# A change to a kernel

A Trainium2 kernel in raw Bass. Each change is traced through the code before it is run; then its result is given, and at the end why.

## The inputs

The reference program's inputs, by name, type and shape:

~~~text
x: float32 [128, 64, 128]
ctx_1024: float32 [128, 64, 128]
mask_BxS2_ff1: float32 [128, 64]
mask_BxS2_bk0: bool [128, 64]
g_xattn: float32 [4]
g_ffn: float32 [4]
L0_xattn_Wq: float32 [1024, 128]
L0_xattn_Wk: float32 [256, 128]
L0_xattn_Wv: float32 [256, 128]
L0_xattn_Wo: float32 [128, 1024]
L0_ffn_W_qkv: float32 [128, 384]
L0_ffn_b_qkv: float32 [384]
L0_ffn_W_gate: float32 [128, 8]
L0_ffn_b_gate: float32 [8]
L0_ffn_W_experts: float32 [8, 128, 128]
L0_ffn_b_experts: float32 [8, 128]
L1_xattn_Wq: float32 [128, 128]
L1_xattn_bq: float32 [128]
L1_xattn_Wk: float32 [128, 128]
L1_xattn_bk: float32 [128]
L1_xattn_Wv: float32 [128, 128]
L1_xattn_bv: float32 [128]
L1_xattn_Wo: float32 [128, 128]
L1_xattn_bo: float32 [128]
L1_ffn_sg: float32 [352, 128]
L1_ffn_su: float32 [352, 128]
L1_ffn_sd: float32 [128, 352]
L1_ffn_rg: float32 [7, 352, 128]
L1_ffn_ru: float32 [7, 352, 128]
L1_ffn_rd: float32 [7, 128, 352]
L1_ffn_wr: float32 [7, 128]
L1_ffn_rb: float32 [7]
L2_xattn_rms_scale: float32 [128]
L2_xattn_q_w: float32 [4, 128, 32]
L2_xattn_kv_w: float32 [2, 1, 128, 32]
L2_xattn_out_w: float32 [4, 32, 128]
L2_ffn_Wr: float32 [128, 8]
L2_ffn_br: float32 [8]
L2_ffn_W1: float32 [8, 128, 512]
L2_ffn_W2: float32 [8, 512, 128]
L3_xattn_Wq: float32 [128, 1024]
L3_xattn_Wk: float32 [128, 1024]
L3_xattn_Wv: float32 [128, 1024]
L3_xattn_Wo: float32 [1024, 128]
L3_ffn_W_r: float32 [128, 128]
L3_ffn_W_k: float32 [128, 128]
L3_ffn_W_v: float32 [128, 128]
L3_ffn_mu_r: float32 [128]
L3_ffn_mu_k: float32 [128]
~~~

## The kernel

This version passes the check below. Parts that the changes do not touch are left out, as marked.

~~~python
# ... lines 1 to 3 stand in the diff
ALU = mybir.AluOpType
ACT = mybir.ActivationFunctionType
F32 = mybir.dt.float32
F32R = mybir.dt.float32r
U8 = mybir.dt.uint8
U32 = mybir.dt.uint32
BF16 = mybir.dt.bfloat16
AX_X = mybir.AxisListType.X
P = 128
B, S, D = 128, 64, 128
NT = B * S // P
GT = 256
TPG = GT // P
BPG = GT // S
NG = B * S // GT
PAIRS = NG // 2
LN_EPS = 1e-5
RMS_EPS = 1e-6
F32_MIN = -3.4028234663852886e38
E_F32 = 2.718281828459045
MASK_FILL = -2.3819763e38
I_FF, E_FF1 = 352, 7
FFN2, E_FF2 = 512, 8
E_FF0 = 8
ROPE_D = 32
CREDIT = 64
SMALL = [
    ("gates", 8), ("ident", 128),
    ("l0x_wq", 1024), ("l0x_wk", 256), ("l0x_wv", 256), ("l0x_wo", 1024),
# ... lines 33 to 42 left out
SMALL_AT, _n = {}, 0
for _name, _w in SMALL:
    SMALL_AT[_name] = (_n, _n + _w)
    _n += _w
SMALL_W = _n
LATE_AT = SMALL_AT["l0x_wq"][0]
FIRST_W = SMALL_AT["l0x_wo"][1]
LATE = ["l3x_wq", "l3x_wk", "l3x_wv", "l3x_wo"]
for _i, _name in enumerate(LATE):
    SMALL_AT[_name] = (LATE_AT + 1024 * _i, LATE_AT + 1024 * (_i + 1))
assert LATE_AT + 1024 * len(LATE) <= SMALL_AT["l1x_wq"][0]
# ... lines 54 to 63 left out
class Layer:
    def __init__(self, n, name, order, uses, body_banks, heads=0, scale=1.0, cross=False,
# ... lines 66 to 68 left out
        self.heads, self.scale, self.cross = heads, scale, cross
# ... lines 70 to 76 left out
    def use(self, item):
        return (self.front if item in self.front else self.body).index(item)
# ... lines 79 to 114 left out
        self.layer, self.pair, self.par = layer, pair, par
# ... lines 116 to 125 left out
        self.sem, self.per, self.base, n = sem, per, {}, self.credit
        for layer in layers:
# ... lines 128 to 131 left out
        per = self.per[g.layer.name]
# ... lines 133 to 136 left out
        self.sems, self.per, self.base, n = sems, per, {}, self.credit
        for layer in layers:
# ... lines 139 to 143 left out
        per = self.per[g.layer.name]
# ... lines 145 to 150 left out
    def bank(self, g, u):
        return self.slots[(g.par * self.uses + u) % len(self.slots)]
# ... lines 153 to 156 left out
def build(nc, x_in, ctx_in, ctxT_in, mask1_in, mask2_in, small_in, late_in, w1_in, w2_in, out):
    layers = make_layers()
    L0X, L0F, L1X, L1F, L2X, L2F, L3X, L3F = layers
    base = {b: CREDIT for b in range(8)}
    bank_base = []
    for layer in layers:
        bank_base.append(dict(base))
        layer.front_ring = Ring((4, 5), len(layer.front), dict(base))
        layer.body_ring = Ring(layer.body_banks, len(layer.body), dict(base))
        rings = [layer.front_ring, layer.body_ring]
        if layer.heads:
# ... lines 168 to 173 left out
    ctx = ExitStack()
    with ctx:
        def sb(name, shape, dt=F32):
            return ctx.enter_context(nc.sbuf_tensor(name, shape, dt))
        def step(name, **per):
            return Step(ctx.enter_context(nc.semaphore(name)), layers, per)
        def dma_step(name, **per):
            return DmaStep([ctx.enter_context(nc.semaphore(f"{name}{i}")) for i in range(2)], layers, per)
        ps = ctx.enter_context(nc.psum_tensor("ps", [P, 8, 512], F32))
# ... lines 183 to 216 left out
        with ExitStack() as shared:
            def sb_shared(name, shape):
                return shared.enter_context(nc.sbuf_tensor(name, shape, F32))
            arena_b = sb_shared("arena_b", [P, 8192])
            arena_a = sb_shared("arena_a", [P, 8192])
            probs = sb_shared("probs", [P, 2, TPG, 16 * S])
            pT = sb_shared("pT", [P, TPG, 8, P])
            oT = sb_shared("oT", [P, TPG, 8, P])
# ... lines 225 to 253 left out
        def w(name):
            a, b = SMALL_AT[name]
            return small[:, a:b]
        filled = [ctx.enter_context(nc.semaphore(f"filled{b}")) for b in range(8)]
        drained = [ctx.enter_context(nc.semaphore(f"drained{b}")) for b in range(8)]
# ... lines 259 to 276 left out
        s_rexp = step("s_rexp", l0f=1, l1f=1)
        s_acc = step("s_acc", l0f=12)
        s_act = step("s_act", l1f=24)
        s_mix = step("s_mix", l3f=6)
        s_relu = step("s_relu", l3f=1)
        s_upd = step("s_upd", l0f=2, l1x=2, l1f=1, l3f=1)
        s_xlo = step("s_xlo", l1f=1)
        s_rank = step("s_rank", l0f=1, l1f=1)
        s_res = step("s_res", l3x=2)
        def sem(name):
            return ctx.enter_context(nc.semaphore(name))
        m_iota, m_const, m_self = sem("m_iota"), sem("m_const"), sem("m_self")
        m_veps, m_rstd, m_xn, m_xt, m_xtev = sem("m_veps"), sem("m_rstd"), sem("m_xn"), sem("m_xt"), sem("m_xtev")
        m_logit, m_gin, m_top, m_exp = sem("m_logit"), sem("m_gin"), sem("m_top"), sem("m_exp")
        m_back = sem("m_back")
        m_got = [sem(f"m_got{i}") for i in range(2)]
        m_pick, m_count, m_place, m_scat, m_table = sem("m_pick"), sem("m_count"), sem("m_place"), sem("m_scat"), sem("m_table")
        m_x = [sem(f"m_x{i}") for i in range(XG)]
        m_w = [sem(f"m_w{i}") for i in range(4)]
        m_y = [sem(f"m_y{i}") for i in range(2)]
        m_tx, m_xhi, m_xlo, m_up, m_act = sem("m_tx"), sem("m_xhi"), sem("m_xlo"), sem("m_up"), sem("m_act")
# ... lines 298 to 303 stand in the diff
        s_m1 = ctx.enter_context(nc.semaphore("s_m1"))
        s_m2 = ctx.enter_context(nc.semaphore("s_m2"))
        s_w1 = ctx.enter_context(nc.semaphore("s_w1"))
        s_hi = ctx.enter_context(nc.semaphore("s_hi"))
        s_lo = ctx.enter_context(nc.semaphore("s_lo"))
        s_late = ctx.enter_context(nc.semaphore("s_late"))
        s_w2 = ctx.enter_context(nc.semaphore("s_w2"))
        s_const = ctx.enter_context(nc.semaphore("s_const"))
        s_zero = ctx.enter_context(nc.semaphore("s_zero"))
        s_tanh = ctx.enter_context(nc.semaphore("s_tanh"))
        s_mask = ctx.enter_context(nc.semaphore("s_mask"))
        s_onemu = ctx.enter_context(nc.semaphore("s_onemu"))
        s_scale = ctx.enter_context(nc.semaphore("s_scale"))
        s_out = ctx.enter_context(nc.semaphore("s_out"))
        s_ready = ctx.enter_context(nc.semaphore("s_ready"))
# ... lines 319 to 324 stand in the diff
            nc2 = 2 if layer is L0X else 8
            arena = arena_a[:, par * 4096:par * 4096 + BPG * nc2 * S]
            return arena.rearrange("p (b c k) -> p b c k", b=BPG, k=S)
        def k_spread(par):
            return arena_a[:, par * 4096:(par + 1) * 4096].rearrange("p (h t) -> p h t", h=16)
        def k_rope(par):
            return arena_b[:, par * 1024:(par + 1) * 1024].rearrange("p (b n) -> p b n", b=BPG)
        def v_small(par):
            return vsmall[:, par, :].rearrange("p (b c e) -> p b c e", b=BPG, e=16)
        def v_rope(par):
            return vsmall[:, par, 0:BPG * 64].rearrange("p (b e) -> p b e", b=BPG)
        def w1_expert(e):
            return w("l1f_shared") if e == 0 else w1_sb[:, (e - 1) * EXPERT1:e * EXPERT1]
        UP1, UP2 = 2 * I_FF, FFN2
        def as_r(ap):
            return ap.bitcast(F32R)
        def up_full(layer, e):
            return w1_expert(e)[:, 0:UP1] if layer is L1F else w2_sb[:, e * EXPERT2:e * EXPERT2 + UP2]
        def up_hi(layer, e):
            if layer is L1F:
                return parts_a[:, e * UP1:(e + 1) * UP1]
# ... lines 346 to 352 left out
        w1_sb = arena_b
        w2_sb = arena_a
        xT_chunk = qT[:, :, 0:4, :].rearrange("p a c t -> p a (c t)")
        xn_all = arena_b[:, :].rearrange("p (n d) -> p n d", d=D)
        def up_pair(e):
            return parts_b[:, bass.ds(e, 2 * UP2)]
        def mask_staged():
            return arena_b[:, 0:NT * S].rearrange("p (n k) -> p n k", k=S)
        def silu_buf(k):
            return kT[:, k % 2, :]
        def bank(b, n=512):
            return ps[:, b, 0:n]
# ... lines 365 to 381 left out
                for i in range(-2, first):
                    iteration(Group(layer, 0, 0).ahead(i))
                if layer is unrolled:
                    for i in range(first, NG - last):
                        iteration(Group(layer, 0, 0).ahead(i))
                    continue
                count = (NG - 2 - first) // 2
                with eng.Fori(0, count) as pair:
                    at = Group(layer, pair, 0).ahead(first)
                    iteration(at, whole=True)
                    iteration(at.ahead(1), whole=True)
                for i in range(first + 2 * count, NG - last):
                    iteration(Group(layer, 0, 0).ahead(i))
        block = ctx.enter_context(nc.Block())
        @block.sync
        def _(sp):
            for s in filled + drained:
                sp.sem_inc(s, CREDIT)
            for s in steps:
                sp.sem_inc(s.sem, s.credit)
            for s in (s_ctx, s_kspread):
# ... lines 403 to 411 stand in the diff
            out_v = out.rearrange("b s d -> (b s) d").rearrange("(n p) d -> p n d", p=P)
            sp.wait_ge(s_const, 3)
            spare = scr[E_FF2 * REGION:ROWS, :].rearrange("(p r) d -> p r d", p=P)
            for i in range(SPARE):
                a, b = 8 * i, min(8 * i + 8, 2 * TILES2)
                sp.dma_start(spare[:, a:b, :],
                             vsmall[:, :, :].rearrange("p a n -> p (a n)")[:, 0:(b - a) * D]
                             .rearrange("p (r d) -> p r d", d=D)).then_inc(m_spare, 16)
            def load_mask(dst, src, sem, n0, n1):
                src_v = src.rearrange("(n b) k -> b n k", b=2)
                for b in range(2):
                    sp.dma_start(dst[b * S:(b + 1) * S, :, :],
                                 src_v[b, n0:n1, :].partition_broadcast(S)).then_inc(sem, 16)
            def start(layer):
                if layer is L0F:
                    sp.wait_ge(s_zero, 2)
                    for b in L0X.body_banks:
                        sp.wait_ge(drained[b], bank_base[1][b])
                    load_mask(mask_staged(), mask1_in, s_m1, 0, NT)
                if layer is L1F:
                    for b in L1X.body_banks:
# ... lines 433 to 458 left out
                row = sp.value_load(table[0:1, 0, i:i + 1], min_val=0, max_val=ROWS - GT)
                sp.dma_start(xg[:, i % XG, :, :],
                             scr[bass.ds(row, GT), :].rearrange("(t p) d -> p t d", p=P)).then_inc(m_x[i % XG], 16)
            def load_weights(i):
                if i >= 4:
                    sp.wait_ge(m_up, 2 * (i - 4) + 2)
                e = sp.value_load(table[0:1, 1, i:i + 1], min_val=0, max_val=EXPERT2 * (E_FF2 - 1))
                sp.dma_start(wbuf[:, i % 4, :], up_pair(e)).then_inc(m_w[i % 4], 16)
            def store_tile(i):
                sp.wait_ge(m_out, i + 1)
                sp.dma_start(scr_y[i * GT:(i + 1) * GT, :].rearrange("(t p) d -> p t d", p=P),
                             acc[:, i % 2, :, :]).then_inc(m_y[i % 2], 16)
            def experts():
                sp.wait_ge(m_total, 1)
                sp.wait_ge(m_zero, 1)
                for e in range(E_FF2):
                    end = sp.value_load(ends[0:1, e:e + 1], min_val=0, max_val=E_FF2 * REGION - GT)
                    sp.dma_start(scr[bass.ds(end, GT), :].rearrange("(t p) d -> p t d", p=P),
                                 acc[:, 0, :, :]).then_inc(m_pad, 16)
                sp.wait_ge(m_pad, 16 * E_FF2)
                sp.wait_ge(m_spare, 16 * SPARE)
# ... lines 480 to 485 stand in the diff
                load_weights(1)
                load_weights(2)
                for i in range(TILES2):
                    if i + 2 < TILES2:
                        load_tile(i + 2)
                    if i + 3 < TILES2:
                        load_weights(i + 3)
                    if i >= 2:
                        store_tile(i - 2)
                store_tile(TILES2 - 2)
                store_tile(TILES2 - 1)
            traverse(sp, do, start, experts)
            sp.wait_ge(s_out, 16 * NG)
        @block.gpsimd
        def _(pool):
            pool.memset(neghalf[:, :], -0.5).then_inc(s_const, 1)
            pool.memset(e_base[:, :], E_F32).then_inc(s_const, 1)
            pool.memset(vsmall[:, :, :], 0.0).then_inc(s_const, 1)
            pool.iota(iota_d, [[1, P]], base=0, channel_multiplier=-1,
                      allow_small_or_imprecise_dtypes=True).then_inc(m_iota, 1)
            pool.iota(ebase[:, :], [[REGION, 8]], base=0, channel_multiplier=0,
# ... lines 507 to 512 left out
            def start(layer):
                if layer is L0F:
                    for b in L0X.body_banks:
                        pool.wait_ge(drained[b], bank_base[1][b])
                    pool.memset(arena_a[:, 0:4096], 0.0).then_inc(s_zero, 1)
                if layer is L2X:
                    for b in L1F.body_banks:
                        pool.wait_ge(drained[b], bank_base[4][b])
                    pool.memset(arena_b[:, 0:2048], 0.0).then_inc(s_zero, 1)
# ... lines 522 to 563 left out
            def do(layer, item, g):
# ... lines 565 to 576 left out
                    pool.tensor_tensor(route[:, 1, 0:n], e_base[:, 0:n], route[:, 0, 0:n],
                                       ALU.pow).then_inc(s_rexp.sem, 1)
                if item[0] == "N":
                    t, nh = item[1], layer.heads
                    pool.wait_ge(s_rv.sem, s_rv.after(g, t))
                    pr = probs[:, g.par, t, 0:nh * S].rearrange("p (h k) -> p h k", k=S)
                    pool.tensor_tensor(pr, pr, rv[:, t, 0:nh].unsqueeze(2).to_broadcast([P, nh, S]),
                                       ALU.mult).then_inc(s_probs.sem, 1)
            traverse(pool, do, start, dispatch, unrolled=L3X)
        @block.tensor
        def _(pe):
            def take(ring, g, u):
                b = ring.bank(g, u)
                pe.wait_ge(drained[b], ring.count(g, u) - 1)
                return b
            def wait_drained(ring, g, u):
                pe.wait_ge(drained[ring.bank(g, u)], ring.count(g, u))
            def last_uses(layer, kinds):
                return [v for v, item in enumerate(layer.front) if item[0] in kinds][-2:]
            def mm(o, lhsT, rhs, start=True, stop=True):
                return nc.tensor.matmul(o, lhsT, rhs, start=start, stop=stop, skip_group_check=True)
# ... lines 598 to 603 stand in the diff
                if layer is L1F:
                    pe.wait_ge(s_w1, 16)
                if layer is L2F:
                    for b in range(8):
                        pe.wait_ge(drained[b], bank_base[5][b])
# ... lines 609 to 614 stand in the diff
                u = layer.use(item)
                kind, j = item[0:2]
                xT = xcT[:, g.par, 0:GT]
                cT = xcT[:, g.par, GT:2 * GT]
                if u == 1:
                    wait_drained(ring, g, 0)
                if kind == "E":
                    i = item[2]
                    b = take(ring, g, u)
                    mm(bank(b), xT[:, j * P:(j + 1) * P],
                       w("l0f_we")[:, i * 512:(i + 1) * 512]).then_inc(filled[b], 1)
                    return
                b = take(ring, g, u)
                o = bank(b)
                if kind == "F":
                    for t in range(TPG):
                        pe.wait_ge(s_xn.sem, s_xn.after(g, t))
                        last = nc.tensor.transpose(o[:, t * P:(t + 1) * P], xn[:, g.par, t, :], ident)
                    if layer is L2X:
                        for t in range(TPG):
                            pe.wait_ge(s_xn.sem, s_xn.after(g, 2 + t))
                            last = nc.tensor.transpose(o[:, GT + t * P:GT + (t + 1) * P], ctxn[:, g.par, t, :], ident)
                    last.then_inc(filled[b], 1)
# ... lines 638 to 640 left out
                if kind == "Q" and layer is not L2X:
                    for i in range(2):
                        c = 2 * j + i
                        last = mm(o[:, i * GT:(i + 1) * GT], w(layer.name + "_wq")[:, c * P:(c + 1) * P], xT)
                elif kind == "K" and layer is not L2X:
                    for i in range(2):
                        c = 2 * j + i
                        last = mm(o[:, i * GT:(i + 1) * GT], w(layer.name + "_wk")[:, c * P:(c + 1) * P], cT)
                elif kind == "Q" or kind == "K":
                    ww = w("l2x_wq") if kind == "Q" else w("l2x_wk")
                    for i in range(2):
                        last = mm(o[:, i * GT:(i + 1) * GT], ww[:, i * P:(i + 1) * P], xT if kind == "Q" else cT)
                elif kind == "QK":
                    mm(o[:, 0:GT], w(layer.name + "_wq"), xT)
                    last = mm(o[:, GT:2 * GT], w(layer.name + "_wk"), cT if layer.cross else xT)
                elif kind == "V":
                    src = cT if layer.cross else xT
                    wv = w(layer.name + "_wv")
                    seqs = [j] if layer is L3X else range(BPG)
                    n = {"l3x": 512, "l0x": 128, "l0f": 64, "l1x": 64, "l2x": 32}[layer.name]
                    for i, q in enumerate(seqs):
                        for half in range(2):
                            ww = wv if layer is L2X else wv[:, half * n:(half + 1) * n]
                            last = mm(o[half * S:(half + 1) * S, i * n:(i + 1) * n],
                                      src[:, q * S:(q + 1) * S], ww)
                elif kind == "G":
                    ne = layer.experts
                    for t in range(TPG):
                        last = mm(o[:, t * ne:(t + 1) * ne], xT[:, t * P:(t + 1) * P], w(layer.name + "_wg"))
                elif kind == "C":
                    pe.wait_ge(s_route.sem, s_route.after(g, 8))
                    for t in range(TPG):
                        last = nc.tensor.transpose(o[0:8, t * P:(t + 1) * P], comb[:, g.par, t, :], ident)
                elif kind == "Z":
                    wait_drained(ring, g, layer.use(("C", 0)))
                    last = mm(o[:, 0:D], combT[0:8, g.par, j * P:(j + 1) * P], w("l0f_be")[0:8, :])
                last.then_inc(filled[b], 1)
            def heads_times_values(layer, g, t, u, ut):
                ring = layer.body_ring
                for j in range(2):
# ... lines 681 to 703 stand in the diff
                if kind in ("L", "M", "H", "P", "N"):
                    return
                if item in layer.front:
                    front(layer, item, g)
                    return
                u = layer.use(item) if kind != "S" else None
                xT = xcT[:, g.par, 0:GT]
                if kind == "S":
                    t = item[1]
                    b = take(layer.score_ring, g, t)
                    o = score_bank(b)
                    if t == 0:
                        for v in last_uses(layer, ("Q", "K", "QK")):
                            wait_drained(fr, g, v)
                        if layer in (L0F, L1X):
                            pe.wait_ge(s_kspread.sem(g), s_kspread.all(g))
                    if layer in (L0F, L1X):
                        pe.sem_inc(s_ready, 1)
                        for half in range(2):
                            for hb in range(2):
                                rows = slice(half * S, (half + 1) * S)
                                last = mm(o[hb * S:(hb + 1) * S, half * 512:(half + 1) * 512],
                                          qT[rows, g.par, 0, t * P + hb * S:t * P + (hb + 1) * S],
                                          k_spread(g.par)[rows, 8 * half:8 * half + 8,
                                                          t * P + hb * S:t * P + (hb + 1) * S])
                    if layer is L2X:
                        for hb in range(2):
                            last = mm(o[hb * S:(hb + 1) * S, 0:4 * S],
                                      qT[:, g.par, 0, t * P + hb * S:t * P + (hb + 1) * S],
                                      k_rope(g.par)[:, 2 * t + hb, :])
                    if layer in (L0X, L3X):
                        pe.sem_inc(s_ready, 1)
                        for c in range(8):
                            for half in range(2):
                                rows = slice(half * S, (half + 1) * S)
                                for hb in range(2):
                                    last = mm(o[hb * S:(hb + 1) * S, half * 512 + c * S:half * 512 + (c + 1) * S],
                                              qT[rows, g.par, c, t * P + hb * S:t * P + (hb + 1) * S],
                                              k_heads(g.par)[rows, c // 4 if layer is L0X else c, 2 * t + hb, :])
                    last.then_inc(filled[b], 1)
                elif kind == "T":
                    t = item[1]
                    pe.wait_ge(s_probs.sem, s_probs.after(g, t))
                    nchunk = layer.heads * S // P
                    for j in range(layer.uses["T"]):
# ... lines 749 to 753 left out
                        last.then_inc(filled[b], 1)
                elif kind == "A":
# ... lines 756 to 760 left out
                    if layer in (L0X, L3X):
                        heads_times_values(layer, g, t, u, ut)
                        return
                    for j in range(layer.uses["A"]):
# ... lines 765 to 767 left out
                            if v == j or layer.uses["A"] == 1:
                                wait_drained(ring, g, ut + v)
                        if layer is L2X:
                            for c in range(2):
                                last = mm(o[:, c * P:(c + 1) * P], pT[:, t, c, :],
                                          v_rope(g.par)[:, 2 * t:2 * t + 2, :])
                        else:
                            for c in range(8):
                                last = mm(o[:, c * 32:(c + 1) * 32], pT[:, t, c, :],
                                          v_small(g.par)[:, 2 * t:2 * t + 2, c, :])
                        last.then_inc(filled[b], 1)
                elif kind == "X":
                    t = item[1]
                    wait_drained(ring, g, layer.use(("A", t)))
                    b = take(ring, g, u)
                    nc.tensor.transpose(bank(b)[:, 0:P], o_sb[:, t, :], ident).then_inc(filled[b], 1)
                elif kind == "W":
                    t = item[1]
                    chunks = 8 if layer in (L0X, L3X) else 1
                    if chunks == 8:
                        for v in range(layer.uses["A"]):
                            wait_drained(ring, g, layer.use(("A", t)) + v)
# ... lines 790 to 795 stand in the diff
                    last.then_inc(filled[b], 1)
                elif kind == "U":
                    e, c = item[1:]
                    if item == ("U", 0, 0):
                        pe.wait_ge(s_xlo.sem, s_xlo.after(g, 0))
                    if c == 0 and first_of(g):
                        pe.wait_ge(s_lo, e + 1)
                    b = take(ring, g, u)
                    r0, n = HID1[c] if layer is L1F else (2 * c * P, P)
                    for i in range(2):
                        a = r0 + i * (I_FF if layer is L1F else P)
                        hi, lo = (as_r(v(layer, e)[:, a:a + n]) for v in (up_hi, up_lo))
                        o = bank(b)[0:n, i * GT:(i + 1) * GT]
                        mm(o, hi, as_r(xhi[:, g.par, :]), stop=False)
                        mm(o, hi, as_r(xlo[:, g.par, :]), start=False, stop=False)
                        last = mm(o, lo, as_r(xhi[:, g.par, :]), start=False)
                    last.then_inc(filled[b], 1)
                elif kind == "D":
                    e = item[1]
                    nch = 3 if layer is L1F else 4
                    for c in range(nch if layer is L1F else 2):
                        wait_drained(ring, g, layer.use(("U", e, c)))
                    b = take(ring, g, u)
                    for t in range(TPG):
                        for c in range(nch):
# ... lines 821 to 828 left out
                            last = mm(bank(b)[:, t * D:(t + 1) * D],
                                      qT[0:n, e % 2, c, t * P:(t + 1) * P], rhs, start=c == 0, stop=c == nch - 1)
                    last.then_inc(filled[b], 1)
                elif kind == "KF":
                    pe.wait_ge(s_mix.sem, s_mix.after(g, 5))
                    b = take(ring, g, u)
                    mm(bank(b)[:, 0:GT], w("l3f_wk"), qT[:, g.par, 1, :]).then_inc(filled[b], 1)
                elif kind == "RF":
                    b = take(ring, g, u)
                    for t in range(TPG):
                        last = mm(bank(b)[:, t * D:(t + 1) * D], qT[:, g.par, 0, t * P:(t + 1) * P], w("l3f_wr"))
                    last.then_inc(filled[b], 1)
                elif kind == "VF":
                    pe.wait_ge(s_relu.sem, s_relu.after(g, 0))
                    b = take(ring, g, u)
                    for t in range(TPG):
                        last = mm(bank(b)[:, t * D:(t + 1) * D], qT[:, g.par, 3, t * P:(t + 1) * P], w("l3f_wv"))
                    last.then_inc(filled[b], 1)
            def logits(c):
# ... lines 848 to 857 left out
                for t in range(CHUNK):
                    last = mm(bank(6)[:, t * 8:(t + 1) * 8], xT_chunk[:, c % 2, t * P:(t + 1) * P], w("l2f_wg"))
                last.then_inc(m_logit, 1)
            def counts(c):
# ... lines 862 to 865 left out
                mm(bank(7, width), ltri[:, :], pick[:, c, :], stop=False)
                for t in range(CHUNK):
                    n = CHUNK - t
                    last = mm(bank(7)[:, (t + 1) * 8:width].rearrange("p (n e) -> p n e", e=8), ones[:, :],
# ... lines 870 to 872 left out
            def turn(i):
# ... lines 874 to 879 left out
            def up(i):
                pe.wait_ge(m_xlo, i + 1)
                pe.wait_ge(m_w[i % 4], 16 * (i // 4 + 1))
                for j in range(2):
                    if i >= 2:
                        pe.wait_ge(m_act, 2 * (i - 2) + j + 1)
                    for k in range(2):
# ... lines 887 to 889 left out
                        mm(o, hi, as_r(xhi[:, i % 2, :]), stop=False)
                        mm(o, hi, as_r(xlo[:, i % 2, :]), start=False, stop=False)
                        last = mm(o, lo, as_r(xhi[:, i % 2, :]), start=False)
                    last.then_inc(m_up, 1)
            def down(i, e):
# ... lines 895 to 897 left out
                for t in range(TPG):
                    for c in range(4):
                        last = mm(bank(4 + i % 2)[:, t * D:(t + 1) * D], qT[:, i % 2, c, t * P:(t + 1) * P],
                                  w2_sb[:, bass.ds(e + (FFN2 + c * D), D)], start=c == 0, stop=c == 3)
                last.then_inc(m_down, 1)
            def experts():
# ... lines 904 to 909 left out
                turn(0)
                for i in range(TILES2):
                    if i + 1 < TILES2:
                        turn(i + 1)
# ... lines 914 to 922 left out
        def _(act):
            def wait_filled(ring, g, u):
                b = ring.bank(g, u)
                act.wait_ge(filled[b], ring.count(g, u))
# ... lines 927 to 929 left out
            def start(layer):
                if layer is L0X:
# ... lines 932 to 934 left out
                if layer is L1X:
# ... lines 936 to 939 left out
                    nc.scalar.dma_start(small[:, LATE_AT:LATE_AT + 1024 * len(LATE)], late_in).then_inc(s_late, 16)
# ... lines 941 to 949 left out
                if layer in (L1F, L2F):
# ... lines 951 to 956 left out
                    for e in range(8):
                        nc.scalar.activation(as_r(up_hi(layer, e)), up_full(layer, e), ACT.Copy).then_inc(s_hi, 1)
            def do(layer, item, g):
# ... lines 960 to 964 left out
                if kind == "F":
# ... lines 966 to 969 left out
                    elif layer is L1F:
                        nc.scalar.activation(xcT[:, g.par, 0:GT], bank(b, GT), ACT.Copy)
                        nc.scalar.activation(as_r(xhi[:, g.par, :]), bank(b, GT), ACT.Copy).then_inc(drained[b], 1)
                    else:
                        nc.scalar.activation(xcT[:, g.par, 0:GT], bank(b, GT), ACT.Copy).then_inc(drained[b], 1)
                elif kind == "Q" and layer is not L2X:
                    b = wait_filled(fr, g, u)
                    j = item[1]
                    nc.scalar.activation(qT[:, g.par, 2 * j:2 * j + 2, :].rearrange("p c t -> p (c t)"), bank(b),
                                         ACT.Copy).then_inc(drained[b], 1)
# ... lines 980 to 986 left out
                elif kind == "V" and layer in (L0X, L3X):
# ... lines 988 to 990 left out
                    last = nc.scalar.activation(o, bank(b), ACT.Copy)
                    last.then_inc(drained[b], 1)
                elif kind == "V" and layer is L1X:
                    b = wait_filled(fr, g, u)
                    for half in range(2):
                        rows = slice(half * S, (half + 1) * S)
                        last = nc.scalar.activation(v_small(g.par)[rows, :, :, half * 8:(half + 1) * 8],
                                                    bank(b)[rows, 0:BPG * 64].rearrange("p (q c d) -> p q c d", c=8, d=8),
                                                    ACT.Copy)
                    last.then_inc(drained[b], 1)
                elif kind == "V" and layer is L2X:
                    b = wait_filled(fr, g, u)
                    for half in range(2):
                        rows = slice(half * S, (half + 1) * S)
                        last = nc.scalar.activation(v_rope(g.par)[rows, :, half * 32:(half + 1) * 32],
                                                    bank(b)[rows, 0:BPG * 32].rearrange("p (q d) -> p q d", d=32),
                                                    ACT.Copy)
                    last.then_inc(drained[b], 1)
                elif kind == "C":
                    b = wait_filled(fr, g, u)
                    nc.scalar.activation(combT[:, g.par, :], bank(b, GT)[0:8, :], ACT.Copy).then_inc(drained[b], 1)
                elif kind == "P" and layer is L0F:
# ... lines 1013 to 1016 left out
                    for h in range(layer.heads):
                        last = nc.scalar.activation(probs[:, g.par, t, h * S:(h + 1) * S],
                                                    score_bank(b)[:, h * S:(h + 1) * S], ACT.Exp,
                                                    bias=negmax[:, t, h:h + 1], scale=layer.scale,
                                                    accum_out=sm[:, t, h:h + 1])
                    last.then_inc(drained[b], 1)
                elif kind == "P":
                    t = item[1]
                    if layer in (L1X, L2X):
                        act.wait_ge(s_sub.sem, s_sub.after(g, t))
                    else:
                        wait_drained(layer.score_ring, g, t)
                    pr = probs[:, g.par, t, 0:layer.heads * S]
                    nc.scalar.activation(pr, pr, ACT.Exp, scale=layer.scale).then_inc(s_exp.sem, 1)
                elif kind == "T":
                    t = item[1]
                    for j in range(layer.uses["T"]):
                        b = wait_filled(ring, g, u + j)
                        n = min(4, layer.heads * S // P)
                        nc.scalar.activation(pT[:, t, 4 * j:4 * j + n, :].rearrange("p c t -> p (c t)"),
                                             bank(b, n * P), ACT.Copy).then_inc(drained[b], 1)
                elif kind == "A" and layer in (L0X, L3X):
                    t = item[1]
                    for j in range(2):
                        b = wait_filled(ring, g, u + j)
                        if layer is L0X:
                            o = oT[:, t, 4 * j:4 * j + 4, :].rearrange("p i (b q) -> p b i q", b=2)
                            i = bank(b).rearrange("p (b i q) -> p b i q", b=2, i=4)
                        else:
                            o = oT[:, t, 4 * j:4 * j + 4, :].rearrange("p c t -> p (c t)")
                            i = bank(b)
                        nc.scalar.activation(o, i, ACT.Copy).then_inc(drained[b], 1)
                elif kind == "X":
                    t = item[1]
                    b = wait_filled(ring, g, u)
                    nc.scalar.activation(oT[:, t, 0, :], bank(b, P), ACT.Copy).then_inc(drained[b], 1)
                elif kind == "U" and layer is L1F:
                    e, c = item[1:]
                    n = HID1[c][1]
                    b = wait_filled(ring, g, u)
                    k = 3 * e + c
                    before = up_stages[k - 2]
                    gb = g if k >= 2 else g.back(1)
                    wait_drained(ring, gb, layer.use(before))
                    nc.scalar.activation(silu_buf(k)[0:n, :], bank(b)[0:n, 0:GT], ACT.Silu).then_inc(s_act.sem, 1)
                elif kind == "U":
                    e, c = item[1:]
                    b = wait_filled(ring, g, u)
                    nc.scalar.activation(qT[:, e % 2, 2 * c:2 * c + 2, :].rearrange("p c t -> p (c t)"), bank(b),
                                         ACT.Gelu).then_inc(drained[b], 1)
                elif kind == "RF":
                    b = wait_filled(ring, g, u)
                    act.wait_ge(s_upd.sem, s_upd.after(g.back(2), 0))
                    nc.scalar.activation(acc[:, g.par, :, :].rearrange("p t d -> p (t d)"), bank(b, GT),
                                         ACT.Sigmoid).then_inc(drained[b], 1)
            def turned(i):
# ... lines 1073 to 1075 left out
                nc.scalar.activation(as_r(xhi[:, i % 2, :]), bank(6 + i % 2, GT), ACT.Copy).then_inc(m_xhi, 1)
            def experts():
                for c in range(NCHUNK):
                    if c >= 2:
                        act.wait_ge(m_logit, c - 1)
                    for q in range(2):
                        act.wait_ge(m_xt, 2 * c + q + 1)
                        nc.scalar.activation(xT_chunk[:, c % 2, q * 512:(q + 1) * 512], bank(4 + q),
                                             ACT.Copy).then_inc(m_xtev, 1)
# ... lines 1085 to 1097 left out
        def _(dve):
            def wait_filled(ring, g, u):
                b = ring.bank(g, u)
                dve.wait_ge(filled[b], ring.count(g, u))
# ... lines 1102 to 1104 left out
            def start(layer):
                if layer is not L0X:
# ... lines 1107 to 1109 left out
                if layer is L0X:
# ... lines 1111 to 1138 left out
                if layer is L0X:
# ... lines 1140 to 1244 left out
            def softmax(layer, g, t):
                nh = layer.heads
# ... lines 1247 to 1276 left out
            def softmax_sum(layer, g, t):
                nh = layer.heads
# ... lines 1279 to 1287 left out
            def residual(layer, g, t, src, extra=None):
                return dve.scalar_tensor_tensor(out=xt(g, t), in0=src, scalar=tgate[:, layer.n:layer.n + 1],
                                                in1=xt(g, t), op0=ALU.mult, op1=ALU.add)
            def do(layer, item, g):
# ... lines 1292 to 1294 left out
                if kind == "L":
                    if layer is L0X and type(g.pair) is int and (g.pair, g.par) == (1, 0):
# ... lines 1297 to 1311 left out
                elif kind == "K" and layer is not L2X:
                    b = wait_filled(fr, g, u)
                    j = item[1]
                    last = dve.tensor_copy(arena_b[:, g.par * 4096 + j * 512:g.par * 4096 + (j + 1) * 512], bank(b))
# ... lines 1316 to 1337 left out
                elif kind == "V" and layer is L0F:
                    b = wait_filled(fr, g, u)
                    for half in range(2):
                        rows = slice(half * S, (half + 1) * S)
                        bv = w(layer.name + "_bv")[rows, :].rearrange("p (c d) -> p c d", d=8)
                        last = dve.tensor_tensor(v_small(g.par)[rows, :, :, half * 8:(half + 1) * 8],
                                                 bank(b)[rows, 0:BPG * 64].rearrange("p (q c d) -> p q c d", c=8, d=8),
# ... lines 1345 to 1350 left out
                elif kind == "A" and layer in (L0F, L1X, L2X):
# ... lines 1352 to 1355 left out
                    src = bank(b, c * 2 * e).rearrange("p (c b e) -> p c b e", b=2, e=e)
                    if layer is L0F:
                        wait_drained(fr, g, layer.use(("Z", t)))
                    for half in range(2):
                        rows = slice(half * S, (half + 1) * S)
                        o = o_sb[rows, t, :].rearrange("p (c e) -> p c e", e=e)
                        if layer is L0F:
                            moe = acc[rows, g.par, t, :].rearrange("p (c e) -> p c e", e=e)
                            last = dve.tensor_tensor(o, src[rows, :, half, :], moe, ALU.add)
                        elif layer is L1X:
                            bv = w("l1x_bv")[rows, :].rearrange("p (c e) -> p c e", e=e)
                            last = dve.tensor_tensor(o, src[rows, :, half, :], bv, ALU.add)
                        else:
                            last = dve.tensor_copy(o, src[rows, :, half, :])
# ... lines 1370 to 1373 left out
                elif kind == "E":
# ... lines 1375 to 1379 left out
                    for i in range(4):
                        e = 4 * j + i
                        src, cw = bank(b)[:, i * D:(i + 1) * D], comb[:, g.par, t, e:e + 1]
                        if e == 0:
                            add = dve.tensor_scalar(a, src, cw, None, ALU.mult)
                        else:
                            add = dve.scalar_tensor_tensor(out=a, in0=src, scalar=cw, in1=a,
# ... lines 1387 to 1415 left out
                elif kind == "D":
# ... lines 1417 to 1420 left out
                    else:
                        r = e - 1 if layer is L1F else e
                        for t in range(TPG):
                            src = bank(b)[:, t * D:(t + 1) * D]
                            if e == 0:
                                last = dve.tensor_scalar(acc[:, g.par, t, :], src, comb[:, g.par, t, r:r + 1], None, ALU.mult)
                            else:
                                last = dve.scalar_tensor_tensor(out=acc[:, g.par, t, :], in0=src,
# ... lines 1429 to 1598 left out
def _pack_small(np, a):
    def rows(v, n=P):
# ... lines 1601 to 1606 left out
    def value_bias(v):
        v = v.reshape(8, 2, 8)
        return np.concatenate([rows(v[:, 0].reshape(-1), S), rows(v[:, 1].reshape(-1), S)], 0)
# ... lines 1610 to 1621 left out
    p["l0x_wo"] = a["L0_xattn_Wo"].reshape(D, 2, 2, 4, 64).transpose(2, 4, 1, 3, 0).reshape(P, 1024)
# ... lines 1623 to 1625 left out
    p["l0f_wg"], p["l0f_bg"] = a["L0_ffn_W_gate"], rows(a["L0_ffn_b_gate"])
# ... lines 1627 to 1631 left out
    p["l1x_bq"], p["l1x_bk"], p["l1x_bv"] = col(a["L1_xattn_bq"]), col(a["L1_xattn_bk"]), rows(a["L1_xattn_bv"])
    p["l1x_wo"], p["l1x_bo"] = a["L1_xattn_Wo"].T, rows(a["L1_xattn_bo"])
    p["l1f_wg"], p["l1f_bg"] = a["L1_ffn_wr"].T, rows(a["L1_ffn_rb"])
# ... lines 1635 to 1642 left out
    p["l2f_wg"], p["l2f_bg"] = a["L2_ffn_Wr"], rows(a["L2_ffn_br"])
    p["l3x_wq"], p["l3x_wk"], p["l3x_wv"] = a["L3_xattn_Wq"], a["L3_xattn_Wk"], value_cols(a["L3_xattn_Wv"])
    p["l3x_wo"] = a["L3_xattn_Wo"].reshape(8, P, D).transpose(1, 0, 2).reshape(P, 1024)
    p["l3f_wr"], p["l3f_wk"], p["l3f_wv"] = a["L3_ffn_W_r"].T, a["L3_ffn_W_k"].T, a["L3_ffn_W_v"].T
    p["l3f_mur"], p["l3f_muk"] = col(a["L3_ffn_mu_r"]), col(a["L3_ffn_mu_k"])
    p["gates"] = rows(np.stack([a["g_xattn"], a["g_ffn"]], 1).reshape(-1))
    p["ident"] = np.eye(P, dtype=np.float32)
    p["earlier"] = rows((np.arange(8)[:, None] > np.arange(8)[None, :]).astype(np.float32).reshape(-1))
    half = ROPE_D // 2
    d = np.arange(P) % ROPE_D
    timescale = np.float32(10000.0) ** (np.float32(2.0 / ROPE_D) * (d % half).astype(np.float32))
    sign = np.where(d < half, -1.0, 1.0).astype(np.float32)[:, None]
# ... lines 1655 to 1664 left out
    return (np.concatenate([p[name] for name, _ in SMALL], 1), np.concatenate([p[name] for name in LATE], 1), np.concatenate(w1, 1), np.concatenate(w2, 1))
def kernel(**inputs):
    import numpy as _np
    import concourse.bacc as _bacc
    from concourse import mybir as _mybir
    from concourse.bass_utils import run_bass_kernel_spmd as _run
# ... lines 1671 to 1673 left out
    named = {
        "x": a["x"], "ctx": a["ctx_1024"], "ctxT": ctxT, "mask1": a["mask_BxS2_ff1"], "mask2": a["mask_BxS2_bk0"],
# ... lines 1676 to 1688 left out
~~~

## The check

Each version is built for the chip and then run in the instruction-level simulator with its race detector on. The run must end, and the outputs must be finite and agree with the reference within bounds. A version can fail by a data race, a semaphore race, a deadlock, NaN or inf, wrong values, a read of memory that it has not written, or a refusal by the build. The simulator fills memory that was never written with NaN and refuses most reads of bytes that still belong to an earlier tile. The race detector takes semaphore waits and drains, with what follows from them, as order. Queue order serves between TensorE's matmuls and transposes, except in the row-tile case below; on another engine it does not order a compute instruction's write after an earlier compute instruction's read, whatever the distance. It also counts as data races, when nothing orders them, two engines on one PSUM bank and 32-partition quadrant, reads included; two matmuls from different row tiles of one tiling mode into one bank and quadrant; and two Pool instructions in which different Q7 cores both read or both write the same 16 partitions, the cores being counted from each operand's start partition. A wait on an engine's compute instruction covers its earlier compute instructions. Most reads of SBUF or PSUM bytes last written under another tensor's name are refused, padding included.

## Change 1, to the kernel above

~~~diff
--- before.py
+++ after.py
@@ -1,3 +1,4 @@
+import itertools
 from contextlib import ExitStack
 import concourse.bass as bass
 from concourse import mybir
@@ -298,6 +299,7 @@
         m_down, m_out = sem("m_down"), sem("m_out")
         m_spare, m_zero, m_total, m_pad = sem("m_spare"), sem("m_zero"), sem("m_total"), sem("m_pad")
         s_small = ctx.enter_context(nc.semaphore("s_small"))
+        s_swap = ctx.enter_context(nc.semaphore("s_swap"))
         s_rest = ctx.enter_context(nc.semaphore("s_rest"))
         s_x0 = ctx.enter_context(nc.semaphore("s_x0"))
         s_x = ctx.enter_context(nc.semaphore("s_x"))
@@ -319,6 +321,7 @@
         steps = [s_stats, s_aggr, s_veps, s_rstd, s_xn, s_rope, s_mx, s_masked, s_sub,
                  s_exp, s_sum, s_rv, s_probs, s_route, s_rexp, s_acc, s_act, s_mix, s_relu, s_upd, s_rank, s_xlo, s_res]
         ident = w("ident")
+        wo_swapped = arena_b[:, 6144:7168]
         def k_heads(par):
             return arena_b[:, par * 4096:par * 4096 + 2048].rearrange("p (c b k) -> p c b k", b=BPG, k=S)
         def v_heads(layer, par):
@@ -403,9 +406,14 @@
                 for i in range(2):
                     sp.sem_inc(s.sems[i], s.credit)
             x_v = x_in.rearrange("b s d -> (b s) d").rearrange("(n p) d -> p n d", p=P)
+            def swap_wo(src, a, b):
+                for half in range(2):
+                    sp.dma_start(wo_swapped[half * S:(half + 1) * S, :],
+                                 src[(1 - half) * S:(2 - half) * S, a:b]).then_inc(s_swap, 16)
             n = TPG * 2
             sp.dma_start(x_sb[:, 0:n, :], x_v[:, 0:n, :]).then_inc(s_x0, 16)
             sp.dma_start(small[:, 0:FIRST_W], small_in[:, 0:FIRST_W]).then_inc(s_small, 16)
+            swap_wo(small_in, *SMALL_AT["l0x_wo"])
             sp.dma_start(x_sb[:, n:NT, :], x_v[:, n:NT, :]).then_inc(s_x, 16)
             sp.dma_start(small[:, FIRST_W:SMALL_W], small_in[:, FIRST_W:SMALL_W]).then_inc(s_rest, 16)
             ctx_v = ctx_in.rearrange("b s d -> (b s) d").rearrange("(n p) d -> p n d", p=P)
@@ -480,6 +488,8 @@
                 sp.wait_ge(m_table, 1)
                 sp.wait_ge(m_scat, 16 * NT)
                 sp.wait_ge(s_lo, 16)
+                a = LATE.index("l3x_wo") * 1024
+                swap_wo(late_in, a, a + 1024)
                 load_tile(0)
                 load_weights(0)
                 load_tile(1)
@@ -598,6 +608,7 @@
             def start(layer):
                 if layer is L0X:
                     pe.wait_ge(s_small, 16)
+                    pe.wait_ge(s_swap, 32)
                     pe.wait_ge(s_const, 3)
                 if layer is L0F:
                     pe.wait_ge(s_rest, 16)
@@ -609,6 +620,7 @@
                     pe.wait_ge(s_w2, 16)
                 if layer is L3X:
                     pe.wait_ge(s_late, 16)
+                    pe.wait_ge(s_swap, 64)
                     pe.wait_ge(m_out, TILES2)
             def front(layer, item, g):
                 ring = layer.front_ring
@@ -681,23 +693,22 @@
                     wait_drained(ring, g, ut + j)
                 banks = [take(ring, g, u + j) for j in range(2)]
                 pe.sem_inc(s_ready, 1)
-                blocks = [(0, hb) for hb in range(2)] if layer is L0X else [(i, hb) for i in range(4) for hb in range(2)]
-                for turn in ((0, 1), (1, 0)):
-                    halves = (0, 1) if turn == (0, 1) else (1, 0)
-                    for i, hb in blocks:
-                        for half in halves:
-                            j = turn[half]
-                            rows = slice(half * S, (half + 1) * S)
-                            if layer is L0X:
-                                last = mm(bank(banks[j])[rows, hb * 256:(hb + 1) * 256],
-                                          v_heads(layer, g.par)[rows, 2 * t + hb, j, :],
-                                          pT[rows, t, 4 * j:4 * j + 4, hb * S:(hb + 1) * S])
-                            else:
-                                last = mm(bank(banks[j])[rows, i * P + hb * S:i * P + (hb + 1) * S],
-                                          v_heads(layer, g.par)[rows, 2 * t + hb, 4 * j + i, :],
-                                          pT[rows, t, 4 * j + i, hb * S:(hb + 1) * S])
-                            if turn == (1, 0) and (i, hb) == blocks[-1]:
-                                last.then_inc(filled[banks[j]], 1)
+                n = 1 if layer is L0X else 4
+                for halves in ((0, 1), (1, 0)):
+                    for i, half, hb in itertools.product(range(n), halves, range(2)):
+                        j = half if halves == (0, 1) else 1 - half
+                        rows = slice(half * S, (half + 1) * S)
+                        to = slice((half ^ hb) * S, ((half ^ hb) + 1) * S)
+                        if layer is L0X:
+                            last = mm(bank(banks[j])[to, hb * 256:(hb + 1) * 256],
+                                      v_heads(layer, g.par)[rows, 2 * t + hb, j, :],
+                                      pT[rows, t, 4 * j:4 * j + 4, hb * S:(hb + 1) * S])
+                        else:
+                            last = mm(bank(banks[j])[to, i * P + hb * S:i * P + (hb + 1) * S],
+                                      v_heads(layer, g.par)[rows, 2 * t + hb, 4 * j + i, :],
+                                      pT[rows, t, 4 * j + i, hb * S:(hb + 1) * S])
+                        if halves == (1, 0) and (i, hb) == (n - 1, 1):
+                            last.then_inc(filled[banks[j]], 1)
             def do(layer, item, g):
                 ring, fr = layer.body_ring, layer.front_ring
                 kind = item[0]
@@ -790,6 +801,15 @@
                     else:
                         wait_drained(ring, g, layer.use(("X", t)))
                     b = take(ring, g, u)
+                    if chunks == 8:
+                        for c in range(8):
+                            for hb in range(2):
+                                toks = slice(hb * S, (hb + 1) * S)
+                                wo = w(layer.name + "_wo") if hb == 0 else wo_swapped
+                                last = mm(bank(b)[toks, 0:D], oT[:, t, c, toks], wo[:, c * D:(c + 1) * D],
+                                          start=c == 0, stop=c == 7)
+                        last.then_inc(filled[b], 1)
+                        return
                     for c in range(chunks):
                         last = mm(bank(b)[:, 0:D], oT[:, t, c, :], w(layer.name + "_wo")[:, c * D:(c + 1) * D],
                                   start=c == 0, stop=c == chunks - 1)
~~~

### Trace

1. The diff, hunk by hunk.
 - `import itertools`.
 - New semaphore `s_swap`.
 - New view `wo_swapped = arena_b[:, 6144:7168]`, 1024 fp32 columns.
 - Sync prologue: `swap_wo` issues two DMAs of 64 partitions each, from `small_in`, each adding 16 to `s_swap`.
 - Sync `experts()`: the same two DMAs from `late_in[:, 3072:4096]`, after the waits on `m_table`, `m_scat` and `s_lo`.
 - PE `start`: `s_swap` >= 32 for L0X, >= 64 for L3X.
 - `heads_times_values`: output partitions become `to`, from `half ^ hb`, and the loops are reordered.
 - Item `W` of L0X and L3X: 16 matmuls of 64 output partitions, choosing `w(..."_wo")` or `wo_swapped` by `hb`.

2. Are the bytes of `wo_swapped` free in L0X? `k_heads(par)` covers columns 0:2048 and 4096:6144. The K evacuation writes `par * 4096 + j * 512`. `l0x_wk` has 256 columns, two chunks, so j = 0 only. For L3X 1024 columns give j = 0..3, ending at 6144. Columns 6144:7168 are outside both. The name is `arena_b` itself, written by DMA under that name. `mask_staged()` at L0F covers 0:4096 and waits first for the L0X body banks to drain. These uses are disjoint.

3. Is the L3X copy safe against `xn_all`? `xn_all` is all 8192 columns, rows of 128; columns 6144:7168 are tiles 48 to 55. The new DMAs follow `sp.wait_ge(m_scat, 16 * NT)`, 1024 for 64 tiles, and `m_table`. The scatter depends on routing, which depends on `m_logit` and the transposes. The waits cover the printed consumers' chain. Scatter bodies and any later gather destination are in left-out lines, so nothing more is concluded about them.

4. Counts of `s_swap`: the first pair totals 32, and PE waits for exactly all of it. The second pair takes it to 64, and PE waits for 64. Could the second pair supply part of the first count? It is issued only after L2F routing, which needs PE to be well past its L0X start. Only full totals are waited on, so partial DMA increments do no harm, and no increment can be confused with another.

5. Do the values match? In `heads_times_values`, data of `half` for block `hb` lands at partitions `(half ^ hb) * 64`. With hb = 0 this is the old place, and `wo` is unswapped. With hb = 1 partitions 0:64 hold half 1. `wo_swapped[0:64]` was loaded from `src[64:128]`, which is half 1's weights, and `wo_swapped[64:128]` from `src[0:64]`. The evacuation into `oT` keeps partitions. L0X columns `hb * 256` map through the `(b i q)` rearrangement to tokens of block hb; L3X columns `i * P + hb * S` do so directly. The `late_in` slice starts at `LATE.index("l3x_wo") * 1024` = 3072, the right block. The sums agree with the reference algebra.

6. Item `W`: lhsT `oT[:, t, c, toks]` is 128 partitions by 64 columns, output `[64, 128]`. For c = 0..7 both hb groups accumulate in one bank. hb = 0 is on quadrants 0 and 1, hb = 1 on 2 and 3. Does the second `start=True` clear the first group? The Trainium skill's PSUM page says `first_mm` clears by bank and written quadrants, so groups on different quadrants are independent. Both contract over all 128 rows, so they share one full-height row tile. The final increment sits on the last matmul and covers the earlier ones. This item holds.

7. Now the row tiles of `heads_times_values`. Contraction rows are `slice(half * S, ...)`: half 0 uses row tile 0, half 1 uses row tile 64. M is 64, so each output selects a 64-wide column tile through `to`. L0X, n = 1, first pass `halves = (0, 1)`, j = half:
 - half 0, hb 0: bank 0 of the pair, partitions 0:64.
 - half 0, hb 1: bank 0, partitions 64:128.
 - half 1, hb 0: bank 1, partitions 64:128.
 - half 1, hb 1: bank 1, partitions 0:64.
 Second pass `(1, 0)`, j = 1 - half:
 - half 1, hb 0: bank 0, partitions 64:128.
 - half 1, hb 1: bank 0, partitions 0:64.
 - half 0, hb 0: bank 1, partitions 0:64.
 - half 0, hb 1: bank 1, partitions 64:128.

8. Do two row tiles meet in one bank and quadrant? Bank 0, quadrants 2 and 3: written by row tile 0 in the first pass (half 0, hb 1) and by row tile 64 in the second (half 1, hb 0). Quadrants 0 and 1 of bank 0 meet likewise, and bank 1 mirrors it. In the removed code the output partitions were `rows`, so half 0 always wrote 0:64 and half 1 always 64:128. Two row tiles shared a bank but never a quadrant. That separation is gone.

9. Does anything order the two passes? `take` waits for `drained` only before the first pass. `pe.sem_inc(s_ready, 1)` also precedes both, and nothing in between waits on PE. `filled` is incremented only in the second pass. Could the two intervening half 1 matmuls serve as a fence? The TensorE page of the Trainium skill states starts and ends monotone in program order, yet its matmuls on distinct row groups overlap about 4 ns apart. The PSUM page says two TensorE writes from different row tiles of one tiling mode into one bank and quadrant raise a collision. The check excludes queue order across row tiles. First-pass half 0 to first-pass half 1 is itself a cross-row-tile edge, so no chain through it counts.

10. L3X, n = 4. First trip i = 0: half 0 writes bank 0, columns 0:64 at partitions 0:64 and 64:128 at partitions 64:128. A middle trip i = 2 uses columns 256:384, the last i = 3 uses 384:512. The second pass opens with half 1, hb 0, i = 0 on bank 0, partitions 64:128, where half 0's i = 3, hb 1 wrote just before the half 1 pair. Columns differ, but the conflict goes by bank and quadrant. The same fault recurs.

11. Weighing: addresses, swapped weights, accumulation groups and semaphore counts close on the printed lines. The row-tile conflict exists in every group and t of L0X, the first layer, with no wait between the passes. It is met long before the L3X reload. The forecast is a data race in PSUM between TensorE row tiles; the remaining chance of a pass lies in the detector accepting the same-tile matmuls between the passes as order.

Verdict before the run: it fails with a data race (chance of passing: 13 in 100).

### Result

The version failed with a data race.

~~~text
PsumBankConflict: PSUM bank conflict (core 0): PE WRITE(ps) and the earlier PE WRITE(ps) both use PSUM bank 6, partitions 64-95, and nothing orders them: the earlier instruction is PE instruction #188 and engine PE is only synchronized with PE instructions through #152. PSUM collision: two Tensor Engine matmuls from different row tiles (stationary operands at SBUF partitions 0 and 64, tiling mode 64x64) write the same PSUM bank quadrant (partitions 64-127 and 64-127) without ordering. The PE array runs different row tiles of one tiling mode concurrently; on trn2 this is NRT error 1004 (PSUM_COLLISION) at 4 or more fp32 columns per matmul and silently wrong sums at 1-2 columns.
Prior Instruction I-3373 :  PE Matmult out=[dt.float32@ps_set+265472:[[4096, 64], [1, 256]]] in=[dt.float32@pT_set+64:[[2048, 64], [128, 4], [1, 64]], dt.float32@arena_a_set+128:[[8192, 64], [1, 64]]] start_tensor_calc=True stop_tensor_calc=True tile_size=(64, 64) tile_position=(0, 64) 
Current Instruction I-3376 :  PE Matmult out=[dt.float32@ps_set+265216:[[4096, 64], [1, 256]]] in=[dt.float32@pT_set+131072:[[2048, 64], [128, 4], [1, 64]], dt.float32@arena_a_set+524288:[[8192, 64], [1, 64]]] start_tensor_calc=True stop_tensor_calc=True tile_size=(64, 64) tile_position=(64, 64) 
~~~

## Trying a fix

Steps 7 to 9 found it. PE #188, I-3373, is half 0, hb 1 at `tile_position=(0, 64)`; I-3376 is half 1, hb 0 at `(64, 64)`. Both write bank 6, partitions 64-127. Choosing the bank by `half` separates the row tiles; the evacuation must follow.

~~~diff
--- before.py
+++ after.py
@@ -695,19 +695,18 @@
                 pe.sem_inc(s_ready, 1)
                 n = 1 if layer is L0X else 4
-                for halves in ((0, 1), (1, 0)):
-                    for i, half, hb in itertools.product(range(n), halves, range(2)):
-                        j = half if halves == (0, 1) else 1 - half
+                for j in range(2):
+                    for i, half, hb in itertools.product(range(n), range(2), range(2)):
                         rows = slice(half * S, (half + 1) * S)
                         to = slice((half ^ hb) * S, ((half ^ hb) + 1) * S)
                         if layer is L0X:
-                            last = mm(bank(banks[j])[to, hb * 256:(hb + 1) * 256],
+                            last = mm(bank(banks[half])[to, j * 256:(j + 1) * 256],
                                       v_heads(layer, g.par)[rows, 2 * t + hb, j, :],
                                       pT[rows, t, 4 * j:4 * j + 4, hb * S:(hb + 1) * S])
                         else:
-                            last = mm(bank(banks[j])[to, i * P + hb * S:i * P + (hb + 1) * S],
+                            last = mm(bank(banks[half])[to, (4 * j + i) * S:(4 * j + i + 1) * S],
                                       v_heads(layer, g.par)[rows, 2 * t + hb, 4 * j + i, :],
                                       pT[rows, t, 4 * j + i, hb * S:(hb + 1) * S])
-                        if halves == (1, 0) and (i, hb) == (n - 1, 1):
-                            last.then_inc(filled[banks[j]], 1)
+                        if (j, i, hb) == (1, n - 1, 1):
+                            last.then_inc(filled[banks[half]], 1)
             def do(layer, item, g):
                 ring, fr = layer.body_ring, layer.front_ring
@@ -1060,11 +1059,9 @@
                     for j in range(2):
                         b = wait_filled(ring, g, u + j)
-                        if layer is L0X:
-                            o = oT[:, t, 4 * j:4 * j + 4, :].rearrange("p i (b q) -> p b i q", b=2)
-                            i = bank(b).rearrange("p (b i q) -> p b i q", b=2, i=4)
-                        else:
-                            o = oT[:, t, 4 * j:4 * j + 4, :].rearrange("p c t -> p (c t)")
-                            i = bank(b)
-                        nc.scalar.activation(o, i, ACT.Copy).then_inc(drained[b], 1)
+                        for hb in range(2):
+                            to = slice((j ^ hb) * S, ((j ^ hb) + 1) * S)
+                            last = nc.scalar.activation(oT[to, t, :, hb * S:(hb + 1) * S],
+                                                        bank(b)[to, :].rearrange("p (c q) -> p c q", q=S), ACT.Copy)
+                        last.then_inc(drained[b], 1)
                 elif kind == "X":
                     t = item[1]
~~~

Each bank now receives one row tile only, at both column tiles, so the reported pair cannot meet. Each partition half holds 8 chunks of 64 columns, exactly 512. Two ScalarE copies restore every block's tokens in `oT`; one `filled` and one `drained` increment per bank remain. The swapped weights still match. The remaining risk is a fault in left-out uses of `arena_b` that the early stop hid, such as the L3X reload, and it is moderate. Chance of passing: 80 in 100.

The patched version passed the check.

The run confirms the cure: each bank of the pair now takes one row tile, while both column tiles and the swapped `wo` stay in use; the patched version was not run on a chip. No wait was added. ScalarE now empties the pair with four copies of 64 partitions instead of two of 128. The L3X branch passed in the same run, and no run tested it alone. The printed lines show no other place to mend.

## Why change 1 failed

The rule is that matmuls from different row tiles of one tiling mode may not write one bank and quadrant unordered, even at disjoint columns. It is in the message and the Trainium skill's PSUM page. The removed code wrote `[rows, ...]`, so half 0 stayed on partitions 0:64 and half 1 on 64:128 of either bank. The message gives error 1004 for such a collision at 4 or more fp32 columns per matmul, and these matmuls have 256; the failing version was not run on a chip.

The trace in hindsight. The forecast was right. Steps 8 and 9 decided it: the two row tiles meet in one bank and quadrant, and nothing orders them. The message settles step 11's doubt: for the check, the two matmuls between the passes gave no order. Step 10's L3X recurrence follows from the same lines but was not reached in the failing run. Step 3 left the scatter and gather bodies open because they are left out. The patched version passed, so the first fault hid no second one that the check finds.

To carry over. When a change moves matmul outputs to other partitions or banks, or their operands to other row partitions, list row tile, bank and quadrant for every matmul across all passes, and check that two row tiles of one tiling mode never meet in one bank and quadrant without something that orders them; queue order does not.
